# Convolution plus GDN kernel: who computes the first unit's bases, and a separate path for the last unit's squares, norms, scaling and stores

A Trainium2 kernel in raw Bass, reviewed for correctness before it was run.

## The reference

~~~python
import numpy as np
import jax
import jax.numpy as jnp
def _softmax(x, axis=-1):
    return jax.nn.softmax(x, axis=axis)
def _gelu(x):
    return jax.nn.gelu(x, approximate=True)
def _silu(x):
    return jax.nn.silu(x)
def _sigmoid(x):
    return jax.nn.sigmoid(x)
def _layernorm(x, axis=-1, eps=1e-05):
    m = jnp.mean(x, axis=axis, keepdims=True)
    v = jnp.var(x, axis=axis, keepdims=True)
    return (x - m) / jnp.sqrt(v + eps)
def _scatter_add(tgt, idx, src, axis=0):
    return tgt.at[idx].add(src)
def _segment_sum(src, seg, n):
    return jax.ops.segment_sum(src, seg, n)
kernel_name = 'mk_conv_seq_d2_conv_nchw192_r2_a106ce'
def setup_inputs(seed: int=0):
    np.random.seed(seed)
    _w = jnp.asarray
    def _rec_inputs():
        import jax
        import jax.numpy as jnp
        _gk = jax.random.key(seed)
        x = -4.65e-05 + 0.9999 * jax.random.normal(jax.random.fold_in(_gk, 1), (4, 96, 128, 128), jnp.float32)
        return x
    x = _rec_inputs()
    def _L0_conv_setup():
        import jax, jax.numpy as jnp
        import numpy as np
        DIM = 96
        K = 3
        RED = 4
        B, H, W = (4, 128, 128)
        EPS = 1e-05
        def _make_mask():
            m = np.ones((DIM, 1, K, K), np.float32)
            m[:, :, K // 2, K // 2:] = 0.0
            m[:, :, K // 2 + 1:] = 0.0
            return jnp.asarray(m)
        MASK = _make_mask()
        key = jax.random.key(seed)
        ks = jax.random.split(key, 4)
        r = DIM // RED
        return {'x': jax.random.normal(ks[0], (B, DIM, H, W), jnp.float32), 'w1': jax.random.normal(ks[1], (r, DIM), jnp.float32) * 0.05, 'gamma': jnp.ones((r,), jnp.float32), 'beta': jnp.zeros((r,), jnp.float32), 'running_mean': jnp.zeros((r,), jnp.float32), 'running_var': jnp.ones((r,), jnp.float32), 'w2': jax.random.normal(ks[2], (DIM * K * K, r), jnp.float32) * 0.05, 'b2': jnp.zeros((DIM * K * K,), jnp.float32), 'bias': jnp.zeros((DIM,), jnp.float32)}
    _L0_conv_all = _L0_conv_setup()
    _L0_conv_in = {k: v for k, v in _L0_conv_all.items() if k in ('w1', 'gamma', 'beta', 'running_mean', 'running_var', 'w2', 'b2', 'bias')}
    del _L0_conv_all
    def _L1_conv_setup():
        import jax, jax.numpy as jnp
        import numpy as np
        REPARAM_OFFSET = 2.0 ** (-18)
        PEDESTAL = REPARAM_OFFSET ** 2
        BETA_MIN = 1e-06
        BOUND_BETA = (BETA_MIN + PEDESTAL) ** 0.5
        BOUND_GAMMA = PEDESTAL ** 0.5
        INVERSE = False
        def _nn_init(v):
            return jnp.sqrt(jnp.maximum(v + PEDESTAL, PEDESTAL))
        def _nn_reparam(v, bound):
            return jnp.square(jnp.maximum(v, bound)) - PEDESTAL
        key = jax.random.key(seed)
        N, C, H, W = (4, 96, 128, 128)
        x = jax.random.normal(key, (N, C, H, W), dtype=jnp.float32)
        beta = _nn_init(jnp.ones((C,), dtype=jnp.float32))
        gamma = _nn_init(0.1 * jnp.eye(C, dtype=jnp.float32))
        return {'x': x, 'beta': beta, 'gamma': gamma}
    _L1_conv_all = _L1_conv_setup()
    _L1_conv_in = {k: v for k, v in _L1_conv_all.items() if k in ('beta', 'gamma')}
    del _L1_conv_all
    return {'x': x, 'L0_conv_w1': _L0_conv_in['w1'], 'L0_conv_gamma': _L0_conv_in['gamma'], 'L0_conv_beta': _L0_conv_in['beta'], 'L0_conv_running_mean': _L0_conv_in['running_mean'], 'L0_conv_running_var': _L0_conv_in['running_var'], 'L0_conv_w2': _L0_conv_in['w2'], 'L0_conv_b2': _L0_conv_in['b2'], 'L0_conv_bias': _L0_conv_in['bias'], 'L1_conv_beta': _L1_conv_in['beta'], 'L1_conv_gamma': _L1_conv_in['gamma']}
def reference(x, L0_conv_w1, L0_conv_gamma, L0_conv_beta, L0_conv_running_mean, L0_conv_running_var, L0_conv_w2, L0_conv_b2, L0_conv_bias, L1_conv_beta, L1_conv_gamma):
    import jax
    import jax.numpy as jnp
    def _L0_conv_ref(x, w1, gamma, beta, running_mean, running_var, w2, b2, bias):
        import jax, jax.numpy as jnp
        import numpy as np
        DIM = 96
        K = 3
        RED = 4
        B, H, W = (4, 128, 128)
        EPS = 1e-05
        def _make_mask():
            m = np.ones((DIM, 1, K, K), np.float32)
            m[:, :, K // 2, K // 2:] = 0.0
            m[:, :, K // 2 + 1:] = 0.0
            return jnp.asarray(m)
        MASK = _make_mask()
        b, c, h, w = x.shape
        pooled = x.mean(axis=(2, 3))
        t = pooled @ w1.T
        t = gamma * (t - running_mean) * jax.lax.rsqrt(running_var + EPS) + beta
        t = jax.nn.relu(t)
        wt = t @ w2.T + b2
        wt = wt.reshape(b * DIM, 1, K, K) * jnp.tile(MASK, (b, 1, 1, 1))
        out = jax.lax.conv_general_dilated(x.reshape(1, b * c, h, w), wt, window_strides=(1, 1), padding=((1, 1), (1, 1)), feature_group_count=b * DIM, dimension_numbers=('NCHW', 'OIHW', 'NCHW'))
        out = out + jnp.tile(bias, (b,))[None, :, None, None]
        return out.reshape(b, c, h, w)
    def _L1_conv_ref(x, beta, gamma):
        import jax, jax.numpy as jnp
        import numpy as np
        REPARAM_OFFSET = 2.0 ** (-18)
        PEDESTAL = REPARAM_OFFSET ** 2
        BETA_MIN = 1e-06
        BOUND_BETA = (BETA_MIN + PEDESTAL) ** 0.5
        BOUND_GAMMA = PEDESTAL ** 0.5
        INVERSE = False
        def _nn_init(v):
            return jnp.sqrt(jnp.maximum(v + PEDESTAL, PEDESTAL))
        def _nn_reparam(v, bound):
            return jnp.square(jnp.maximum(v, bound)) - PEDESTAL
        beta_eff = _nn_reparam(beta, BOUND_BETA)
        gamma_eff = _nn_reparam(gamma, BOUND_GAMMA)
        x2 = x * x
        denom_sq = jnp.einsum('nchw,ic->nihw', x2, gamma_eff)
        denom_sq = denom_sq + beta_eff[None, :, None, None]
        norm = jnp.sqrt(denom_sq) if INVERSE else jax.lax.rsqrt(denom_sq)
        return x * norm
    def _gn(v, G=32, eps=1e-05):
        B_, C_, H_, W_ = v.shape
        g = v.reshape(B_, G, C_ // G, H_, W_)
        m = jnp.mean(g, axis=(2, 3, 4), keepdims=True)
        s = jnp.var(g, axis=(2, 3, 4), keepdims=True)
        return ((g - m) / jnp.sqrt(s + eps)).reshape(v.shape)
    def _ln_c(v, eps=1e-06):
        m = jnp.mean(v, axis=1, keepdims=True)
        s = jnp.var(v, axis=1, keepdims=True)
        return (v - m) / jnp.sqrt(s + eps)
    def _ln_t(v, eps=1e-05):
        m = jnp.mean(v, axis=-1, keepdims=True)
        s = jnp.var(v, axis=-1, keepdims=True)
        return (v - m) / jnp.sqrt(s + eps)
    def _to_tokens(v):
        B_, C_, H_, W_ = v.shape
        return v.reshape(B_, C_, H_ * W_).transpose(0, 2, 1)
    def _from_tokens(t, like):
        B_, C_, H_, W_ = like.shape
        return t.transpose(0, 2, 1).reshape(B_, C_, H_, W_)
    x = _L0_conv_ref(x, L0_conv_w1, L0_conv_gamma, L0_conv_beta, L0_conv_running_mean, L0_conv_running_var, L0_conv_w2, L0_conv_b2, L0_conv_bias)
    x = _L1_conv_ref(x, L1_conv_beta, L1_conv_gamma)
    return x
_drawn_inputs = setup_inputs
def setup_inputs(seed=0):
    import zlib
    import numpy as np
    out = dict(_drawn_inputs(seed))
    spreads = {'L0_conv_gamma': (1.0, 0.6),
     'L0_conv_beta': (0.0, 0.1),
     'L0_conv_running_mean': (0.0, 0.1),
     'L0_conv_running_var': (1.0, 0.6),
     'L0_conv_b2': (0.0, 0.1),
     'L0_conv_bias': (0.0, 0.1),
     'L1_conv_beta': (1.0, 0.2)}
    factors = {'L0_conv_w1': 8.0, 'L1_conv_gamma': 5.155}
    for name, (base, spread) in spreads.items():
        noise = np.random.default_rng([zlib.crc32(name.encode()), seed]).standard_normal(out[name].shape)
        drawn = base * np.exp(spread * noise) if base else spread * noise
        out[name] = jnp.asarray(drawn.astype(out[name].dtype))
    for name, factor in factors.items():
        out[name] = (out[name] * factor).astype(out[name].dtype)
    return out
~~~

## The kernel before

This version passed the check below.

~~~python
from contextlib import ExitStack
import numpy as np
import concourse.bass as bass
from concourse import mybir
F32 = mybir.dt.float32
BF16 = mybir.dt.bfloat16
ALU = mybir.AluOpType
ACT = mybir.ActivationFunctionType
AX = mybir.AxisListType
BN_EPS = 1e-5
OFFSET = 2.0 ** -18
PEDESTAL = OFFSET ** 2
BETA_BOUND = (1e-6 + PEDESTAL) ** 0.5
GAMMA_BOUND = PEDESTAL ** 0.5
def steps(text):
    return tuple((w.rstrip("0123456789"), int(w[len(w.rstrip("0123456789")):] or 0)) for w in text.split())
ACT_STEPS = tuple(map(steps, (
    "rsqrt0 square2 base rsqrt1 rsqrt2 ahead0 pool2 rsqrt3 ahead1 pool3",
    "rsqrt0 square2 base rsqrt1 rsqrt2 ahead0 pool4 rsqrt3 ahead1 pool5",
    "rsqrt0 square2 base rsqrt1 rsqrt2 hidden taps ahead0 rsqrt3 ahead1",
    "rsqrt0 square2 base rsqrt1 rsqrt2 ahead0 pool0 rsqrt3 ahead1 pool1")))
PE_STEPS = tuple(map(steps, (
    "den0 den1 den2 next den3 after",
    "den0 den1 den2 next den3 after",
    "den0 den1 den2 hidden next taps den3 after",
    "den0 den1 den2 next den3 after")))
SP_STEPS = tuple(map(steps, (
    "store0 move0 store1 move1 store2 move2 late5 store3",
    "store0 move0 store1 move1 load0 store2 move2 load1 store3",
    "store0 move0 store1 move1 load2 store2 move2 store3",
    "store0 move0 store1 move1 load3 store2 move2 load4 store3")))
POOL_STEPS = tuple(map(steps, (
    "scale0 square3 scale1 scale2 scale3",
    "scale0 square3 scale1 scale2 scale3",
    "scale0 square3 scale1 scale2 scale3",
    "scale0 square3 scale1 scale2 scale3")))
PACK = (("w1", 72), ("w2", 384), ("bias", 3), ("bn", 4), ("beta", 1), ("gamma", 96))
SLOTS = 3
QUARTERS = 4
UP_LEFT, UP, UP_RIGHT, LEFT = range(4)
TAPS = 4
TAP_AT = {UP_LEFT: (0, 0), UP: (0, 1), UP_RIGHT: (0, 2), LEFT: (1, 0)}
def conv_gdn(nc, x, par, biasrow, out):
    B, C, H, W = x.shape
    QR = H // QUARTERS
    CD = C // SLOTS
    P = C + CD
    ROWS, COLS = QR + 1, W + 1
    UR = 8
    UNITS = QR // UR
    N = UR * W
    BANK = 512
    G = P // TAPS
    BIAS_PARTS = 3
    CUT = QR // 2
    PIECES = [(h, s) for h in range(2) for s in range(SLOTS)]
    ACT_SLOT, PE_SLOTS = 1, (0, 2)
    CONVS = UNITS * SLOTS
    NORMS = UNITS * QUARTERS
    assert P == 128 and N % BANK == 0 and UNITS % 2 == 0
    ctx = ExitStack()
    with ctx:
        def sb(name, shape, dt=F32):
            return ctx.enter_context(nc.sbuf_tensor(name, shape, dt))
        def sem(name):
            return ctx.enter_context(nc.semaphore(name))
        ximg = sb("ximg", [P, 2, SLOTS, ROWS * COLS])
        y = sb("y", [P, 2, SLOTS, N])
        yd = sb("yd", [C, 2, N])
        sq = sb("sq", [C, QUARTERS, N])
        norm = sb("norm", [C, QUARTERS, N])
        pool_out = sb("pool_out", [P, 2, (QR - CUT + 1) * COLS], BF16)
        part = sb("part", [P, len(PIECES) + 1])
        taps = sb("taps", [P, 2 * SLOTS * TAPS])
        diag = sb("diag", [P, 2, SLOTS, P])
        ident = sb("ident", [P, P])
        hid = sb("hid", [P, TAPS])
        bnw = sb("bnw", [P, 6])
        own_tap = sb("own_tap", [P, TAPS])
        beta_e = sb("beta_e", [C, 1])
        gam_e = sb("gam_e", [C, C])
        par_s = sb("par_s", [P, par.shape[1]])
        w1r = sb("w1r", [P, SLOTS, TAPS, G])
        bias_f = sb("bias_f", [BIAS_PARTS * 32, 2, SLOTS * P])
        bias_b = sb("bias_b", [BIAS_PARTS * 32, SLOTS * P], BF16)
        bias_p = sb("bias_p", [BIAS_PARTS * 32, SLOTS, P], BF16)
        ones = sb("ones", [BIAS_PARTS * 32, BANK], BF16)
        at = 0
        cols = {}
        for name, n in PACK:
            cols[name] = par_s[:, at:at + n]
            at += n
        w1_s = cols["w1"].rearrange("p (s r) -> p s r", s=SLOTS)
        w2_s = cols["w2"].rearrange("p (s m) -> p s m", s=SLOTS)
        bias_s, bnp, beta_s, gam_s = cols["bias"], cols["bn"], cols["beta"][0:C], cols["gamma"][0:C]
        R = w1_s.shape[2]
        warm = sb("warm", [P, 1])
        acc = ctx.enter_context(nc.psum_tensor("acc", [P, 2, N], F32))
        den = ctx.enter_context(nc.psum_tensor("den", [P, 2, N], F32))
        hid_ps = den[:, 1, 0:1]
        taps_ps = den[:, 1, BANK:BANK + SLOTS * TAPS]
        par_loaded = sem("par_loaded")
        x_loaded = [sem(f"x_loaded{i}") for i in range(len(PIECES))]
        pads_zeroed = sem("pads_zeroed")
        ones_set = sem("ones_set")
        setup = sem("setup")
        setup_own = sem("setup_own")
        bn_root = sem("bn_root")
        consts_ready = sem("consts_ready")
        pooled_act = sem("pooled_act")
        pooled_dve = sem("pooled_dve")
        hid_summed = sem("hid_summed")
        hid_normed = sem("hid_normed")
        hid_ready = sem("hid_ready")
        own_tap_written = sem("own_tap_written")
        taps_summed = sem("taps_summed")
        taps_ready = sem("taps_ready")
        diag_ready = sem("diag_ready")
        ident_ready = sem("ident_ready")
        ident_zeroed = sem("ident_zeroed")
        bias_zeroed = sem("bias_zeroed")
        bias_loaded = sem("bias_loaded")
        bias_split = sem("bias_split")
        based_act = sem("based_act")
        based_pe = sem("based_pe")
        tap_added = sem("tap_added")
        convolved = sem("convolved")
        d_moved = [sem(f"d_moved{i}") for i in range(2)]
        squared = sem("squared")
        squared_d = sem("squared_d")
        summed = sem("summed")
        normed = sem("normed")
        warmed = sem("warmed")
        scaled = sem("scaled")
        stored = [sem(f"stored{g}") for g in range(QUARTERS)]
        def conv_no(b, u, s):
            return b * CONVS + (u * SLOTS + s)
        def norm_no(b, u, g):
            return b * NORMS + (u * QUARTERS + g)
        def unit_no(b, u):
            return b * UNITS + u
        def act_bases(b, u):
            return unit_no(b, u) + 2
        def pe_bases(b, u, s):
            return unit_no(b, u) * len(PE_SLOTS) + PE_SLOTS.index(s)
        def diagonals(b, s):
            place = PE_SLOTS.index(s) if b else len(PE_SLOTS) - 1 - PE_SLOTS.index(s)
            return b * len(PE_SLOTS) + place + 1
        def above_zero(n):
            return not isinstance(n, int) or n > 0
        def img(b):
            if isinstance(b, int):
                return ximg[:, b % 2]
            return ximg[:, bass.ds(b % 2, 1)].rearrange("p o s n -> p (o s) n")
        def img_rows(b, s):
            return img(b)[:, s, :].rearrange("p (r c) -> p r c", c=COLS)
        def tap_in(b, u, s, tap):
            r, c = TAP_AT[tap]
            at = (r + u * UR) * COLS + c
            return img(b)[:, s, at:at + UR * COLS].rearrange("p (r c) -> p r c", c=COLS)[:, :, 0:W]
        def tap_w(b, s, tap):
            at = s * TAPS + tap
            if isinstance(b, int):
                at += (b % 2) * SLOTS * TAPS
                return taps[:, at:at + 1]
            return taps[:, bass.ds((b % 2) * (SLOTS * TAPS) + at, 1)]
        def piece_rows(h):
            return (0, CUT) if h == 0 else (CUT, ROWS)
        def in_rows(ap):
            return ap.rearrange("p (r c) -> p r c", c=W)
        def quarter(u, g):
            return y[0:C, u % 2, g] if g < SLOTS else yd[:, u % 2]
        def out_rows(b, u, g):
            r = g * QR + u * UR
            if isinstance(b, int):
                return out[b, :, r:r + UR, :].rearrange("c r w -> c (r w)")
            return out[bass.ds(b, 1), :, r:r + UR, :].rearrange("o c r w -> (o c) (r w)")
        def load_piece(sp, b, i):
            h, s = PIECES[i]
            r0, r1 = piece_rows(h)
            src = x[b] if isinstance(b, int) else x[bass.ds(b, 1)].rearrange("o c h w -> (o c) h w")
            top = max(r0, 1) if s == 0 else r0
            a = s * QR - 1
            sp.dma_start(img_rows(b, s)[0:C, top:r1, 1:COLS], src[:, a + top:a + r1, :]).then_inc(x_loaded[i], 16)
            a = SLOTS * QR - 1
            sp.dma_start(img_rows(b, s)[C:P, r0:r1, 1:COLS],
                         src[s * CD:(s + 1) * CD, a + r0:a + r1, :]).then_inc(x_loaded[i], 16)
        def move_d(sp, b, u, s):
            sp.wait_ge(convolved, conv_no(b, u, s) + 1)
            sp.dma_start(yd[s * CD:(s + 1) * CD, u % 2], y[C:P, u % 2, s]).then_inc(d_moved[u % 2], 16)
        def store(sp, b, u, g):
            sp.wait_ge(scaled, norm_no(b, u, g) + 1)
            sp.dma_start(out_rows(b, u, g), norm[:, g]).then_inc(stored[g], 16)
        def load_next(sp, b, i):
            h, s = PIECES[i]
            sp.wait_ge(convolved, conv_no(b, 2 * h + 1, s) + 1)
            sp.wait_ge(x_loaded[i], 32 * (b + 2))
            load_piece(sp, b + 2, i)
        def sp_unit(sp, b, u):
            nb, nu = (b, u + 1) if u < UNITS - 1 else (b + 1, 0)
            for what, g in SP_STEPS[u]:
                if what == "store":
                    store(sp, b, u, g)
                elif what == "move" and nb < B:
                    move_d(sp, nb, nu, g)
                elif what in ("load", "late"):
                    lb = b - 1 if what == "late" else b
                    if 0 <= lb < B - 2:
                        load_next(sp, lb, g)
        def first_rows(i, part_of):
            r0, r1 = piece_rows(PIECES[i][0])
            r0, mid = max(r0, 1), (r0 + r1) // 2
            return {"all": (r0, r1), "top": (r0, mid), "end": (mid, r1)}[part_of]
        def first_pool(engine, i, part_of):
            r0, r1 = first_rows(i, part_of)
            engine.wait_ge(x_loaded[i], 32)
            src = img(0)[:, PIECES[i][1], r0 * COLS:r1 * COLS]
            col = len(PIECES) if part_of == "end" else i
            if engine is nc.vector:
                nc.vector.reduce_sum(part[:, col:col + 1], src, AX.X).then_inc(pooled_dve, 1)
            else:
                k = [p[0] for p in POOL_ON_ACT].index(i)
                if k > 1:
                    engine.wait_ge(pooled_act, k - 1)
                nc.scalar.activation(pool_out[:, k % 2, 0:(r1 - r0) * COLS], src, ACT.Copy,
                                     accum_out=part[:, col:col + 1]).then_inc(pooled_act, 1)
        def pool_on_act(act, b, i, k):
            h, s = PIECES[i]
            r0, r1 = piece_rows(h)
            r0 = max(r0, 1)
            act.wait_ge(x_loaded[i], 32 * (b + 1))
            src = img(b)[:, s, r0 * COLS:r1 * COLS]
            n = (b - 1) * len(PIECES) + ACT_POOLS + k
            act.wait_ge(pooled_act, n - 1)
            nc.scalar.activation(pool_out[:, k % 2, 0:(r1 - r0) * COLS], src, ACT.Copy,
                                 accum_out=part[:, i:i + 1]).then_inc(pooled_act, 1)
        def hidden(act, b):
            act.wait_ge(hid_summed, b + 1)
            nc.scalar.activation(bnw[:, 5:6], hid_ps, ACT.Identity, bias=bnw[:, 1:2], scale=bnw[:, 0:1]).then_inc(hid_normed, 1)
            act.wait_ge(hid_normed, b + 1)
            nc.scalar.activation(hid[:, :], own_tap[:, :], ACT.Relu, scale=bnw[:, 5:6]).then_inc(hid_ready, 1)
        def read_taps(act, b):
            act.wait_ge(taps_summed, b + 1)
            if isinstance(b, int):
                dst = taps[:, (b % 2) * SLOTS * TAPS:(b % 2 + 1) * SLOTS * TAPS]
            else:
                dst = taps[:, bass.ds((b % 2) * (SLOTS * TAPS), SLOTS * TAPS)]
            nc.scalar.copy(dst, taps_ps).then_inc(taps_ready, 1)
            act.wait_ge(taps_ready, b + 1)
        def diagonal(act, b, s):
            dst = diag[:, b % 2, s] if isinstance(b, int) else diag[:, bass.ds(b % 2, 1), s].rearrange("p o m -> p (o m)")
            nc.scalar.activation(dst, ident[:, :], ACT.Copy, scale=tap_w(b, s, UP)).then_inc(diag_ready, 1)
        def base(act, b, u, s):
            n = conv_no(b, u, s)
            if above_zero(n - 1):
                act.wait_ge(tap_added, 2 * n - 2)
            nc.scalar.activation(in_rows(acc[:, n_parity(u, s)]), tap_in(b, u, s, UP), ACT.Identity,
                                 bias=bias_s[:, s:s + 1], scale=tap_w(b, s, UP)).then_inc(based_act, 1)
        def n_parity(u, s):
            return (u * SLOTS + s) % 2
        def square(act, b, u, g):
            if above_zero(unit_no(b, u)):
                act.wait_ge(summed, norm_no(b, u, g) - QUARTERS + 1)
            act.wait_ge(convolved, conv_no(b, u, g) + 1)
            nc.scalar.activation(sq[:, g], quarter(u, g), ACT.Square).then_inc(squared, 1)
        def d_count(b, u):
            return (b * (UNITS // 2) + (u // 2 + 1)) * (16 * SLOTS)
        def rsqrt(act, b, u, g):
            act.wait_ge(summed, norm_no(b, u, g) + 1)
            if above_zero(unit_no(b, u)):
                act.wait_ge(stored[g], unit_no(b, u) * 16)
            nc.scalar.activation(norm[:, g], den[0:C, g % 2], ACT.Abs_reciprocal_sqrt,
                                 bias=beta_e[:, 0:1]).then_inc(normed, 1)
        def act_unit(act, b, u, last, pools):
            nb, nu = (b, u + 1) if u < UNITS - 1 else (b + 1, 0)
            conv = not (last and u == UNITS - 1)
            for what, g in ACT_STEPS[u]:
                if what == "ahead" and conv:
                    square(act, nb, nu, g)
                elif what == "square":
                    square(act, b, u, g)
                elif what == "rsqrt":
                    rsqrt(act, b, u, g)
                elif what == "base" and conv:
                    base(act, nb, nu, ACT_SLOT)
                elif what == "pool" and pools:
                    pool_on_act(act, b + 2 if u == UNITS - 1 else b + 1, g, g)
                elif last:
                    continue
                elif what == "hidden":
                    hidden(act, b + 1)
                elif what == "taps":
                    read_taps(act, b + 1)
                    for s in PE_SLOTS:
                        diagonal(act, b + 1, s)
        def hidden_sums(pe, b):
            if b == 0:
                order = [(0, pooled_act, 1), (2, pooled_act, 2), (1, pooled_dve, 1), (4, pooled_act, 3),
                         (3, pooled_dve, 2), (5, pooled_act, 4), (len(PIECES), pooled_dve, 3)]
            else:
                order = [(i, pooled_act, ACT_POOLS + b * len(PIECES)) for i in range(len(PIECES))]
                pe.wait_ge(normed, norm_no(b - 1, TAPS_UNIT, 1) + 1)
            for k, (i, pooled, n) in enumerate(order):
                if b == 0 or k == 0:
                    pe.wait_ge(pooled, n)
                ins = nc.tensor.matmul(hid_ps, w1r[:, (i % len(PIECES) % SLOTS if i < len(PIECES) else SLOTS - 1)].rearrange("p t g -> p (t g)"), part[:, i:i + 1],
                                       start=k == 0, stop=k == len(order) - 1)
                if b == 0 and i == 1:
                    for _ in range(WAKING):
                        nc.tensor.matmul(den[0:P, 0, 0:BANK], bias_p[:, 0], ones[:, :], start=True, stop=True)
            ins.then_inc(hid_summed, 1)
        def tap_sums(pe, b):
            pe.wait_ge(hid_ready, b + 1)
            for s in range(SLOTS):
                at = BANK + s * TAPS
                ins = nc.tensor.matmul(den[:, 1, at:at + TAPS], w2_s[:, s], hid[:, :], start=True, stop=True)
            ins.then_inc(taps_summed, 1)
        def base_on_pe(pe, b, u, s):
            n = conv_no(b, u, s)
            pe.wait_ge(diag_ready, diagonals(b, s))
            if above_zero(n - 1):
                pe.wait_ge(tap_added, 2 * n - 2)
            rows = BANK // W
            src = tap_in(b, u, s, UP)
            for j in range(N // BANK):
                dst = acc[:, n_parity(u, s), j * BANK:(j + 1) * BANK]
                nc.tensor.matmul(dst, diag[:, b % 2, s], src[:, j * rows:(j + 1) * rows], start=True, stop=False)
                ins = nc.tensor.matmul(dst, bias_p[:, s], ones[:, :], start=False, stop=True)
            ins.then_inc(based_pe, 1)
        def denominators(pe, b, u, g, last=False):
            n = norm_no(b, u, g)
            if g < SLOTS:
                pe.wait_ge(squared, unit_no(b, u) * SLOTS + g + 1)
            else:
                pe.wait_ge(squared_d, unit_no(b, u) + 1)
            if above_zero(n - 1):
                pe.wait_ge(normed, n - 1)
            if not last and (u, g) == (TAPS_UNIT, 3):
                pe.wait_ge(taps_ready, b + 2)
            if n == 1:
                pe.wait_ge(taps_ready, 1)
            for j in range(0, N, BANK):
                ins = nc.tensor.matmul(den[0:C, g % 2, j:j + BANK], gam_e[:, :], sq[:, g, j:j + BANK], start=True, stop=True)
            ins.then_inc(summed, 1)
        def pe_unit(pe, b, u, last):
            nb, nu = (b, u + 1) if u < UNITS - 1 else (b + 1, 0)
            fb, fu = (nb, nu + 1) if nu < UNITS - 1 else (nb + 1, 0)
            for what, g in PE_STEPS[u]:
                if what == "den":
                    denominators(pe, b, u, g, last)
                elif what == "hidden" and not last:
                    hidden_sums(pe, b + 1)
                elif what == "taps" and not last:
                    tap_sums(pe, b + 1)
                elif what == "next" and nb < B:
                    base_on_pe(pe, nb, nu, PE_SLOTS[1])
                elif what == "after" and fb < B:
                    base_on_pe(pe, fb, fu, PE_SLOTS[0])
        def n_scaled(b, u, s):
            return norm_no(b, u, s) - 2 * QUARTERS + 1
        def sums(b, u, s):
            return in_rows(acc[:, n_parity(u, s)])
        def blocks_y(u, s):
            return in_rows(y[:, u % 2, s])
        def tap_up_left(dve, b, u, s):
            if (b, u, s) == (0, 0, 0):
                dve.wait_ge(based_act, 1)
            elif s == ACT_SLOT:
                dve.wait_ge(based_act, act_bases(b, u))
            else:
                dve.wait_ge(based_pe, pe_bases(b, u, s))
            if (u, s) == (0, 0):
                dve.wait_ge(taps_ready, b + 1)
            nc.vector.scalar_tensor_tensor(out=sums(b, u, s), in0=tap_in(b, u, s, UP_LEFT), scalar=tap_w(b, s, UP_LEFT),
                                           in1=sums(b, u, s), op0=ALU.mult, op1=ALU.add).then_inc(tap_added, 1)
        def tap_up_right(dve, b, u, s):
            dve.wait_ge(tap_added, 2 * conv_no(b, u, s) + 1)
            if unit_no(b, u) >= 2:
                dve.wait_ge(scaled, n_scaled(b, u, s))
                dve.wait_ge(d_moved[u % 2], d_count(b, u) - 16 * SLOTS)
            nc.vector.scalar_tensor_tensor(out=blocks_y(u, s), in0=tap_in(b, u, s, UP_RIGHT), scalar=tap_w(b, s, UP_RIGHT),
                                           in1=sums(b, u, s), op0=ALU.mult, op1=ALU.add).then_inc(tap_added, 1)
        def tap_left(dve, b, u, s):
            dve.wait_ge(tap_added, 2 * conv_no(b, u, s) + 2)
            nc.vector.scalar_tensor_tensor(out=blocks_y(u, s), in0=tap_in(b, u, s, LEFT), scalar=tap_w(b, s, LEFT),
                                           in1=blocks_y(u, s), op0=ALU.mult, op1=ALU.add).then_inc(convolved, 1)
        def square_d(pool, b, u):
            pool.wait_ge(d_moved[u % 2], d_count(b, u))
            nc.gpsimd.tensor_tensor(sq[:, SLOTS], quarter(u, SLOTS), quarter(u, SLOTS), ALU.mult).then_inc(squared_d, 1)
        def scale(pool, b, u, g):
            pool.wait_ge(normed, norm_no(b, u, g) + 1)
            nc.gpsimd.tensor_tensor(norm[:, g], quarter(u, g), norm[:, g], ALU.mult).then_inc(scaled, 1)
        WAKING = 14
        TAPS_UNIT = UNITS - 2
        POOL_ON_ACT = ((0, "all"), (2, "all"), (4, "all"), (5, "top"))
        POOL_ON_DVE = ((1, "all"), (3, "all"), (5, "end"))
        ACT_POOLS, DVE_POOLS = len(POOL_ON_ACT), len(POOL_ON_DVE)
        block = ctx.enter_context(nc.Block())
        @block.sync
        def _(sp):
            sp.wait_ge(pads_zeroed, 1)
            for i in range(len(PIECES)):
                load_piece(sp, 0, i)
            for i in range(len(PIECES)):
                sp.wait_ge(x_loaded[i], 32)
                load_piece(sp, 1, i)
            for s in range(SLOTS):
                move_d(sp, 0, 0, s)
            for b in range(B):
                for u in range(UNITS):
                    sp_unit(sp, b, u)
            for g in range(QUARTERS):
                sp.wait_ge(stored[g], 16 * UNITS * B)
        @block.scalar
        def _(act):
            act.dma_start(par_s[:, :], par[:, :]).then_inc(par_loaded, 16)
            act.wait_ge(bias_zeroed, 1)
            for i in range(BIAS_PARTS):
                act.dma_start(bias_f[32 * i:32 * i + 1, 0], biasrow[:, :]).then_inc(bias_loaded, 16)
            act.wait_ge(ones_set, 1)
            nc.scalar.activation(warm[:, :], warm[:, :], ACT.Abs_reciprocal_sqrt).then_inc(warmed, 1)
            act.wait_ge(setup, 1)
            nc.scalar.activation(bnw[:, 3:4], bnw[:, 2:3], ACT.Abs_reciprocal_sqrt).then_inc(bn_root, 1)
            for i, part_of in POOL_ON_ACT:
                first_pool(act, i, part_of)
            act.wait_ge(own_tap_written, TAPS + 1)
            act.wait_ge(consts_ready, 1)
            hidden(act, 0)
            act.wait_ge(ident_ready, 1)
            read_taps(act, 0)
            base(act, 0, 0, 0)
            diagonal(act, 0, PE_SLOTS[1])
            base(act, 0, 0, ACT_SLOT)
            diagonal(act, 0, PE_SLOTS[0])
            pool_on_act(act, 1, 0, 0)
            pool_on_act(act, 1, 1, 1)
            square(act, 0, 0, 0)
            square(act, 0, 0, 1)
            for u in range(UNITS - 1):
                act_unit(act, 0, u, False, True)
            with act.Fori(1, B - 1) as b:
                act_unit(act, b - 1, UNITS - 1, False, True)
                for u in range(UNITS - 1):
                    act_unit(act, b, u, False, True)
            act_unit(act, B - 2, UNITS - 1, False, False)
            for u in range(UNITS):
                act_unit(act, B - 1, u, True, False)
        @block.tensor
        def _(pe):
            pe.wait_ge(consts_ready, 1)
            pe.wait_ge(bias_split, 1)
            hidden_sums(pe, 0)
            tap_sums(pe, 0)
            base_on_pe(pe, 0, 0, PE_SLOTS[1])
            base_on_pe(pe, 0, 1, PE_SLOTS[0])
            for b in range(B):
                for u in range(UNITS):
                    pe_unit(pe, b, u, b == B - 1)
        @block.vector
        def _(dve):
            nc.vector.memset(warm[:, :], 1.0).then_inc(ones_set, 1)
            nc.vector.memset(w1r[:, :], 0.0)
            nc.vector.memset(ones[:, :], 1.0)
            nc.vector.memset(bias_f[:, :], 0.0).then_inc(bias_zeroed, 1)
            dve.wait_ge(par_loaded, 16)
            nc.vector.tensor_scalar(bnw[:, 2:3], bnp[:, 3:4], BN_EPS, None, ALU.add).then_inc(setup, 1)
            step = [0]
            def chained(ins):
                step[0] += 1
                ins.then_inc(setup_own, 1)
                dve.wait_ge(setup_own, step[0])
            chained(nc.vector.tensor_scalar(gam_s, gam_s, GAMMA_BOUND, None, ALU.max))
            chained(nc.vector.tensor_tensor(gam_e[:, :], gam_s, gam_s, ALU.mult))
            chained(nc.vector.tensor_scalar(gam_e[:, :], gam_e[:, :], PEDESTAL, None, ALU.subtract))
            chained(nc.vector.tensor_scalar(beta_s, beta_s, BETA_BOUND, None, ALU.max))
            chained(nc.vector.tensor_tensor(beta_e[:, :], beta_s, beta_s, ALU.mult))
            chained(nc.vector.tensor_scalar(beta_e[:, :], beta_e[:, :], PEDESTAL, None, ALU.subtract))
            for t in range(TAPS):
                chained(nc.vector.tensor_copy(w1r[:, :, t, 0:R], w1_s))
            dve.wait_ge(bn_root, 1)
            v, r, q = bnw[:, 2:3], bnw[:, 3:4], bnw[:, 4:5]
            for _ in range(2):
                chained(nc.vector.tensor_tensor(q, r, r, ALU.mult))
                chained(nc.vector.tensor_tensor(q, q, v, ALU.mult))
                chained(nc.vector.tensor_scalar(q, q, -0.5, 1.5, ALU.mult, ALU.add))
                chained(nc.vector.tensor_tensor(r, r, q, ALU.mult))
            chained(nc.vector.tensor_tensor(r, r, bnp[:, 0:1], ALU.mult))
            chained(nc.vector.tensor_tensor(q, r, bnp[:, 2:3], ALU.mult))
            chained(nc.vector.tensor_tensor(bnw[:, 1:2], bnp[:, 1:2], q, ALU.subtract))
            nc.vector.tensor_scalar(bnw[:, 0:1], r, 1.0 / (H * W), None, ALU.mult).then_inc(consts_ready, 1)
            dve.wait_ge(bias_loaded, 16 * BIAS_PARTS)
            b_at, rest, part_b = bias_f[:, 0], bias_f[:, 1], bias_b[:, :]
            for i in range(BIAS_PARTS):
                chained(nc.vector.tensor_copy(part_b, b_at))
                row = slice(32 * i, 32 * i + 32)
                chained(nc.vector.tensor_copy(bias_p[row].rearrange("p s m -> p (s m)"), bias_b[row]))
                chained(nc.vector.tensor_tensor(rest, b_at, part_b, ALU.subtract))
                chained(nc.vector.tensor_copy(b_at, rest))
            nc.vector.tensor_copy(rest[:, 0:1], b_at[:, 0:1]).then_inc(bias_split, 1)
            for i, part_of in POOL_ON_DVE:
                first_pool(dve, i, part_of)
            blocks = [(b, u, s) for b in range(B) for u in range(UNITS) for s in range(SLOTS)]
            for n, block_n in enumerate(blocks):
                tap_up_left(dve, *block_n)
                if n:
                    tap_left(dve, *blocks[n - 1])
                tap_up_right(dve, *block_n)
            tap_left(dve, *blocks[-1])
        @block.gpsimd
        def _(pool):
            nc.gpsimd.memset(ximg[:, :, :, :].rearrange("p b s (r c) -> p (b s r) c", c=COLS)[:, :, 0:1], 0.0)
            nc.gpsimd.memset(ximg[0:C, :, 0, 1:COLS], 0.0).then_inc(pads_zeroed, 1)
            nc.gpsimd.memset(ident[:, :], 0.0).then_inc(ident_zeroed, 1)
            nc.gpsimd.memset(own_tap[:, :], 0.0).then_inc(own_tap_written, 1)
            for t in range(TAPS):
                pool.wait_ge(own_tap_written, t + 1)
                nc.gpsimd.memset(own_tap[t * G:(t + 1) * G, t:t + 1], 1.0).then_inc(own_tap_written, 1)
            pool.wait_ge(own_tap_written, TAPS + 1)
            pool.wait_ge(ident_zeroed, 1)
            nc.gpsimd.affine_select(out=ident[:, :], in_=ident[:, :], compare_op=ALU.not_equal, fill=1.0, base=0,
                                    pattern=[[-1, P]], channel_multiplier=1).then_inc(ident_ready, 1)
            with pool.Fori(0, B) as b:
                for u in range(UNITS):
                    for what, g in POOL_STEPS[u]:
                        if what == "scale":
                            scale(pool, b, u, g)
                        else:
                            square_d(pool, b, u)
_OUT = (4, 96, 128, 128)
def kernel(x, L0_conv_w1, L0_conv_gamma, L0_conv_beta, L0_conv_running_mean, L0_conv_running_var, L0_conv_w2,
           L0_conv_b2, L0_conv_bias, L1_conv_beta, L1_conv_gamma):
    import concourse.bacc as bacc
    from concourse.bass_utils import run_bass_kernel_spmd
    w1t, w2, gammat = np.asarray(L0_conv_w1).T, np.asarray(L0_conv_w2), np.asarray(L1_conv_gamma).T
    C, R = w1t.shape
    CD, G, taps = C // SLOTS, 128 // TAPS, w2.reshape(C, -1, R)
    def by_slots(a):
        return np.stack([np.concatenate([a, a[s * CD:(s + 1) * CD]]) for s in range(SLOTS)], 1)
    w2_rows = np.zeros((TAPS, G, C), np.float32)
    w2_rows[:, :R] = taps[:, :TAPS].transpose(1, 2, 0)
    w2_rows[:, R] = np.asarray(L0_conv_b2).reshape(C, -1)[:, :TAPS].T
    bn = np.zeros((TAPS, G, 4), np.float32)
    for i, a in enumerate((L0_conv_gamma, L0_conv_beta, L0_conv_running_mean, L0_conv_running_var)):
        bn[:, :R, i] = np.asarray(a)
    bn[:, R, 1] = 1.0
    bias = by_slots(np.asarray(L0_conv_bias).reshape(-1, 1))
    fields = {
        "w1": by_slots(w1t).reshape(128, -1),
        "w2": by_slots(w2_rows.reshape(128, C).T).transpose(2, 1, 0).reshape(128, -1),
        "bias": bias.reshape(128, SLOTS),
        "bn": bn.reshape(128, 4),
        "beta": np.pad(np.asarray(L1_conv_beta).reshape(-1, 1), ((0, CD), (0, 0))),
        "gamma": np.pad(gammat, ((0, CD), (0, 0))),
    }
    arrays = {
        "x": np.ascontiguousarray(x),
        "par": np.ascontiguousarray(np.concatenate([fields[name] for name, _ in PACK], 1)),
        "biasrow": np.ascontiguousarray(bias.reshape(128, SLOTS).T.reshape(1, -1)),
    }
    nc = bacc.Bacc("TRN2", target_bir_lowering=False, num_devices=1)
    aps = {n: nc.dram_tensor(f"in_{n}", a.shape, F32, kind="ExternalInput").ap() for n, a in arrays.items()}
    out = nc.dram_tensor("out_y", _OUT, F32, kind="ExternalOutput").ap()
    conv_gdn(nc, out=out, **aps)
    r = run_bass_kernel_spmd(nc, [{f"in_{n}": a for n, a in arrays.items()}], core_ids=[0])
    return r.results[0]["out_y"]
~~~

## The change

The change shortens both ends of the pipeline. At the start, ScalarE computes all three base sums of the first unit, so the first convolutions no longer wait for a diagonal matrix and a TensorE pass; the semaphore formulas for bases and diagonals are renumbered to match. At the end, VectorE, idle after its last tap, takes over the scaling of the last unit from GpSimd. The last unit's fourth quarter is squared, summed, normalised, scaled and stored in two halves of one bank each, so these stages overlap.

~~~diff
--- before.py
+++ after.py
@@ -131,22 +131,23 @@
         summed = sem("summed")
         normed = sem("normed")
         warmed = sem("warmed")
         scaled = sem("scaled")
+        last_squared = sem("last_squared")
+        last_summed = sem("last_summed")
+        last_normed = sem("last_normed")
+        last_scaled = sem("last_scaled")
         stored = [sem(f"stored{g}") for g in range(QUARTERS)]
         def conv_no(b, u, s):
             return b * CONVS + (u * SLOTS + s)
         def norm_no(b, u, g):
             return b * NORMS + (u * QUARTERS + g)
         def unit_no(b, u):
             return b * UNITS + u
         def act_bases(b, u):
-            return unit_no(b, u) + 2
+            return unit_no(b, u) + SLOTS
         def pe_bases(b, u, s):
-            return unit_no(b, u) * len(PE_SLOTS) + PE_SLOTS.index(s)
-        def diagonals(b, s):
-            place = PE_SLOTS.index(s) if b else len(PE_SLOTS) - 1 - PE_SLOTS.index(s)
-            return b * len(PE_SLOTS) + place + 1
+            return (unit_no(b, u) - 1) * len(PE_SLOTS) + PE_SLOTS.index(s) + 1
         def above_zero(n):
             return not isinstance(n, int) or n > 0
         def img(b):
             if isinstance(b, int):
@@ -190,8 +191,15 @@
             sp.dma_start(yd[s * CD:(s + 1) * CD, u % 2], y[C:P, u % 2, s]).then_inc(d_moved[u % 2], 16)
         def store(sp, b, u, g):
             sp.wait_ge(scaled, norm_no(b, u, g) + 1)
             sp.dma_start(out_rows(b, u, g), norm[:, g]).then_inc(stored[g], 16)
+        def last_stores(sp):
+            for g in range(SLOTS):
+                sp.wait_ge(last_scaled, g + 1)
+                sp.dma_start(out_rows(B - 1, UNITS - 1, g), norm[:, g]).then_inc(stored[g], 16)
+            for h, cols in enumerate(HALVES):
+                sp.wait_ge(last_scaled, SLOTS + h + 1)
+                sp.dma_start(out_rows(B - 1, UNITS - 1, SLOTS)[:, cols], norm[:, SLOTS, cols]).then_inc(stored[SLOTS], 16)
         def load_next(sp, b, i):
             h, s = PIECES[i]
             sp.wait_ge(convolved, conv_no(b, 2 * h + 1, s) + 1)
             sp.wait_ge(x_loaded[i], 32 * (b + 2))
@@ -262,8 +270,17 @@
             if above_zero(unit_no(b, u)):
                 act.wait_ge(summed, norm_no(b, u, g) - QUARTERS + 1)
             act.wait_ge(convolved, conv_no(b, u, g) + 1)
             nc.scalar.activation(sq[:, g], quarter(u, g), ACT.Square).then_inc(squared, 1)
+        def last_d(act):
+            act.wait_ge(d_moved[(UNITS - 1) % 2], d_count(B - 1, UNITS - 1))
+            for cols in HALVES:
+                nc.scalar.activation(sq[:, SLOTS, cols], quarter(UNITS - 1, SLOTS)[:, cols], ACT.Square).then_inc(last_squared, 1)
+            act.wait_ge(stored[SLOTS], unit_no(B - 1, UNITS - 1) * 16)
+            for h, cols in enumerate(HALVES):
+                act.wait_ge(last_summed, h + 1)
+                nc.scalar.activation(norm[:, SLOTS, cols], den[0:C, 1, cols], ACT.Abs_reciprocal_sqrt,
+                                     bias=beta_e[:, 0:1]).then_inc(last_normed, 1)
         def d_count(b, u):
             return (b * (UNITS // 2) + (u // 2 + 1)) * (16 * SLOTS)
         def rsqrt(act, b, u, g):
             act.wait_ge(summed, norm_no(b, u, g) + 1)
@@ -278,8 +295,10 @@
                 if what == "ahead" and conv:
                     square(act, nb, nu, g)
                 elif what == "square":
                     square(act, b, u, g)
+                elif what == "rsqrt" and last and (u, g) == (UNITS - 1, SLOTS):
+                    last_d(act)
                 elif what == "rsqrt":
                     rsqrt(act, b, u, g)
                 elif what == "base" and conv:
                     base(act, nb, nu, ACT_SLOT)
@@ -316,9 +335,9 @@
                 ins = nc.tensor.matmul(den[:, 1, at:at + TAPS], w2_s[:, s], hid[:, :], start=True, stop=True)
             ins.then_inc(taps_summed, 1)
         def base_on_pe(pe, b, u, s):
             n = conv_no(b, u, s)
-            pe.wait_ge(diag_ready, diagonals(b, s))
+            pe.wait_ge(diag_ready, b * len(PE_SLOTS) + PE_SLOTS.index(s) + 1)
             if above_zero(n - 1):
                 pe.wait_ge(tap_added, 2 * n - 2)
             rows = BANK // W
             src = tap_in(b, u, s, UP)
@@ -341,13 +360,20 @@
                 pe.wait_ge(taps_ready, 1)
             for j in range(0, N, BANK):
                 ins = nc.tensor.matmul(den[0:C, g % 2, j:j + BANK], gam_e[:, :], sq[:, g, j:j + BANK], start=True, stop=True)
             ins.then_inc(summed, 1)
+        def last_denominators(pe):
+            pe.wait_ge(normed, norm_no(B - 1, UNITS - 1, 1) + 1)
+            for h, cols in enumerate(HALVES):
+                pe.wait_ge(last_squared, h + 1)
+                nc.tensor.matmul(den[0:C, 1, cols], gam_e[:, :], sq[:, SLOTS, cols], start=True, stop=True).then_inc(last_summed, 1)
         def pe_unit(pe, b, u, last):
             nb, nu = (b, u + 1) if u < UNITS - 1 else (b + 1, 0)
             fb, fu = (nb, nu + 1) if nu < UNITS - 1 else (nb + 1, 0)
             for what, g in PE_STEPS[u]:
-                if what == "den":
+                if what == "den" and (b, u, g) == (B - 1, UNITS - 1, SLOTS):
+                    last_denominators(pe)
+                elif what == "den":
                     denominators(pe, b, u, g, last)
                 elif what == "hidden" and not last:
                     hidden_sums(pe, b + 1)
                 elif what == "taps" and not last:
@@ -362,10 +388,10 @@
             return in_rows(acc[:, n_parity(u, s)])
         def blocks_y(u, s):
             return in_rows(y[:, u % 2, s])
         def tap_up_left(dve, b, u, s):
-            if (b, u, s) == (0, 0, 0):
-                dve.wait_ge(based_act, 1)
+            if (b, u) == (0, 0):
+                dve.wait_ge(based_act, s + 1)
             elif s == ACT_SLOT:
                 dve.wait_ge(based_act, act_bases(b, u))
             else:
                 dve.wait_ge(based_pe, pe_bases(b, u, s))
@@ -389,9 +415,16 @@
             nc.gpsimd.tensor_tensor(sq[:, SLOTS], quarter(u, SLOTS), quarter(u, SLOTS), ALU.mult).then_inc(squared_d, 1)
         def scale(pool, b, u, g):
             pool.wait_ge(normed, norm_no(b, u, g) + 1)
             nc.gpsimd.tensor_tensor(norm[:, g], quarter(u, g), norm[:, g], ALU.mult).then_inc(scaled, 1)
-        WAKING = 14
+        WAKING = 11
+        def pool_unit(pool, b, u):
+            for what, g in POOL_STEPS[u]:
+                if what == "scale":
+                    scale(pool, b, u, g)
+                else:
+                    square_d(pool, b, u)
+        HALVES = (slice(0, N // 2), slice(N // 2, N))
         TAPS_UNIT = UNITS - 2
         POOL_ON_ACT = ((0, "all"), (2, "all"), (4, "all"), (5, "top"))
         POOL_ON_DVE = ((1, "all"), (3, "all"), (5, "end"))
         ACT_POOLS, DVE_POOLS = len(POOL_ON_ACT), len(POOL_ON_DVE)
@@ -406,12 +439,13 @@
                 load_piece(sp, 1, i)
             for s in range(SLOTS):
                 move_d(sp, 0, 0, s)
             for b in range(B):
-                for u in range(UNITS):
+                for u in range(UNITS - 1 if b == B - 1 else UNITS):
                     sp_unit(sp, b, u)
+            last_stores(sp)
             for g in range(QUARTERS):
-                sp.wait_ge(stored[g], 16 * UNITS * B)
+                sp.wait_ge(stored[g], 16 * (UNITS * B + (1 if g == SLOTS else 0)))
         @block.scalar
         def _(act):
             act.dma_start(par_s[:, :], par[:, :]).then_inc(par_loaded, 16)
             act.wait_ge(bias_zeroed, 1)
@@ -427,12 +461,12 @@
             act.wait_ge(consts_ready, 1)
             hidden(act, 0)
             act.wait_ge(ident_ready, 1)
             read_taps(act, 0)
-            base(act, 0, 0, 0)
-            diagonal(act, 0, PE_SLOTS[1])
-            base(act, 0, 0, ACT_SLOT)
-            diagonal(act, 0, PE_SLOTS[0])
+            for s in range(SLOTS):
+                base(act, 0, 0, s)
+            for s in PE_SLOTS:
+                diagonal(act, 0, s)
             pool_on_act(act, 1, 0, 0)
             pool_on_act(act, 1, 1, 1)
             square(act, 0, 0, 0)
             square(act, 0, 0, 1)
@@ -450,9 +484,8 @@
             pe.wait_ge(consts_ready, 1)
             pe.wait_ge(bias_split, 1)
             hidden_sums(pe, 0)
             tap_sums(pe, 0)
-            base_on_pe(pe, 0, 0, PE_SLOTS[1])
             base_on_pe(pe, 0, 1, PE_SLOTS[0])
             for b in range(B):
                 for u in range(UNITS):
                     pe_unit(pe, b, u, b == B - 1)
@@ -505,8 +538,19 @@
                 if n:
                     tap_left(dve, *blocks[n - 1])
                 tap_up_right(dve, *block_n)
             tap_left(dve, *blocks[-1])
+            u = UNITS - 1
+            for g in range(SLOTS):
+                dve.wait_ge(normed, norm_no(B - 1, u, g) + 1)
+                if g == SLOTS - 1:
+                    dve.wait_ge(convolved, conv_no(B - 1, u, g) + 1)
+                nc.vector.tensor_tensor(norm[:, g], quarter(u, g), norm[:, g], ALU.mult).then_inc(last_scaled, 1)
+            dve.wait_ge(d_moved[u % 2], d_count(B - 1, u))
+            for h, cols in enumerate(HALVES):
+                dve.wait_ge(last_normed, h + 1)
+                nc.vector.tensor_tensor(norm[:, SLOTS, cols], quarter(u, SLOTS)[:, cols], norm[:, SLOTS, cols],
+                                        ALU.mult).then_inc(last_scaled, 1)
         @block.gpsimd
         def _(pool):
             nc.gpsimd.memset(ximg[:, :, :, :].rearrange("p b s (r c) -> p (b s r) c", c=COLS)[:, :, 0:1], 0.0)
             nc.gpsimd.memset(ximg[0:C, :, 0, 1:COLS], 0.0).then_inc(pads_zeroed, 1)
@@ -518,15 +562,13 @@
             pool.wait_ge(own_tap_written, TAPS + 1)
             pool.wait_ge(ident_zeroed, 1)
             nc.gpsimd.affine_select(out=ident[:, :], in_=ident[:, :], compare_op=ALU.not_equal, fill=1.0, base=0,
                                     pattern=[[-1, P]], channel_multiplier=1).then_inc(ident_ready, 1)
-            with pool.Fori(0, B) as b:
+            with pool.Fori(0, B - 1) as b:
                 for u in range(UNITS):
-                    for what, g in POOL_STEPS[u]:
-                        if what == "scale":
-                            scale(pool, b, u, g)
-                        else:
-                            square_d(pool, b, u)
+                    pool_unit(pool, b, u)
+            for u in range(UNITS - 1):
+                pool_unit(pool, B - 1, u)
 _OUT = (4, 96, 128, 128)
 def kernel(x, L0_conv_w1, L0_conv_gamma, L0_conv_beta, L0_conv_running_mean, L0_conv_running_var, L0_conv_w2,
            L0_conv_b2, L0_conv_bias, L1_conv_beta, L1_conv_gamma):
     import concourse.bacc as bacc
~~~

## The check

The check is the build for the chip, then a run in the instruction-level simulator with its race detector on. The run must end, and the outputs must be finite and agree with the reference within bounds. The ways it can end:

A. it passes
B. a data race: two accesses to the same memory (SBUF, PSUM or DRAM) that nothing orders, a PSUM bank conflict among them
C. a semaphore race: a wait that different increments can meet, or an increment or clear that is not ordered with a wait and can change what the wait sees
D. deadlock or hang: instructions wait on each other for ever, whether the build finds the cycle, the simulator stops, or the run times out
E. NaN or inf turns up in an output or on the way
F. wrong values: finite, but they differ from the reference by more than the check allows
G. a read of memory that was never written or still holds another tile's data, or an access out of bounds
H. the build refuses the kernel: no space, an operand or instruction that the hardware rules do not allow, or a check of the builder such as low-precision accumulation
I. the chip stops the program with an error

## The review, before the run

Sizes: UNITS = 4, SLOTS = 3, N = 1024, B = 4, so the last unit is number 15, its convolutions are 45 to 47 and its norms 60 to 63.

**Start, `based_act`.** ScalarE posts 1, 2, 3 for the three slots of unit 0, and `tap_up_left` waits `s + 1`. Each later unit adds one. Unit 1 needs 4, and `unit_no(b, u) + SLOTS` gives 4.

**Start, `based_pe`.** The first TensorE base is now (0,1,0), then (0,1,2), (0,2,0), (0,2,2), (0,3,0), (0,3,2), (1,0,0). `pe_bases` gives 1 to 7 in that order.

**Diagonals.** ScalarE posts slot 0 then slot 2, both in the prologue and after `read_taps`. The wait `b * len(PE_SLOTS) + PE_SLOTS.index(s) + 1` fits every batch.

**`acc` reuse at the start.** `base(0,0,2)` writes `acc[:, 0]` and waits `tap_added >= 2`, which is the up-right read of convolution 0. That read needs only `based_act >= 1` and `taps_ready`, so there is no cycle. TensorE's (0,1,0) writes `acc[:, 1]` after `tap_added >= 4`, which depends on no TensorE base. Input image piece 2 of `base(0,0,2)` is waited on directly by ScalarE's first pools; piece 1 is ordered through `pooled_dve`, TensorE and `hid_summed`.

**GpSimd's trips.** Three loop trips of four units plus three units make 15 units: `scaled` reaches 60 and `squared_d` 15. The largest waits left are 60 in `store(3,2,3)`, 55 in `tap_up_right`, and 15 in `denominators(3,2,3)`. `normed` and `summed` stop at 63, and nothing waits for 64.

**`sq[:, 3]` at the end.** ScalarE overwrites it in `last_d`. Its last reader is the matmul of (3,2,3); ScalarE passed `summed >= 60` in `rsqrt(3,2,3)` earlier in its own stream. GpSimd's write precedes that matmul through `squared_d`.

**`yd[:, 1]`.** Eight odd units of three moves give 8 × 48 = 384, which is `d_count(3, 3)`. The moves are issued in `sp_unit(3, 2)`, which still runs. ScalarE and VectorE both wait for the full total.

**`den[:, 1]`.** `last_denominators` waits `normed >= 62`, the read by `rsqrt(3,3,1)`, the same bound as before. Each half is 512 fp32, exactly one bank. The Trainium skill's "PSUM — Partial Sum Buffer" says a starting matmul clears its whole bank and that engines collide per bank and quadrant. TensorE filling half 1 while ScalarE reads half 0 touches two different banks, and `rsqrt(3,3,2)` reads `den[:, 0]`.

**`norm`.** `rsqrt` for quarters 0 to 2, and `last_d` for quarter 3, wait `stored[g] >= 240`, 15 earlier stores. VectorE scales after `normed >= 61, 62, 63` or `last_normed >= 1, 2`. `y` is VectorE's own output: quarters 0 and 1 are ordered through `convolved`, square, matmul, rsqrt and `normed`; quarter 2 also has an explicit `convolved >= 48`.

**Stores.** `last_scaled` runs 1 to 5, and the waits are 1, 2, 3, 4, 5. `stored[0..2]` end at 256 and `stored[3]` at 16 × 17 = 272. Two half stores share `stored[3]`, but the only later wait needs both in full, and ScalarE's 240 was passed before either was issued. Their DRAM ranges are disjoint.

**Skipped work.** `sp_unit(3, 3)` held only stores: its moves have `nb == B` and its loads fail `lb < B - 2`.

**Deadlock at the end.** The moves wait on `convolved` up to 48 and on stores of unit 14. Neither needs `last_d` or VectorE's tail.

**Builder and operands.** `HALVES` and `pool_unit` are defined before the block bodies run; `cols` is local wherever it is a loop variable. The two VectorE inputs both start at partition 0. `WAKING` changes only how many scratch matmuls run.

**Numerics.** Slot 2 of unit 0 now takes its bias in fp32 on ScalarE, which is no worse than the split bf16 bias.

The least trusted place is `last_d` with `last_denominators`, where three engines share one quarter in halves; every count there closes.

Chances: A 93, B 2.5, C 1, D 1.5, E 0.3, F 0.7, G 0.3, H 0.5, I 0.2.

Forecast: A.

## The result

The version passed the check.

## Which parts matter

Each of these was run through the same check:

- the change without its part at lines 454 to 528 (from `base_on_pe(pe, 0, 0, PE_SLOTS[1])`) of the kernel before: failed with a data race ("PsumBankConflict: PSUM bank conflict (core 0): PE WRITE(acc) and the earlier DVE WRITE(acc) both use PSUM bank 0, partitions 0-31, and nothing orders them: the earlier instruction is DVE instruction #49 and engine PE is only synchronized with DVE instructions through #45. Two engines may not access one 2048-byte PSUM bank within the same 32-partition quadrant at the same time, reads included and whether or not their bytes overlap (here partitions 0-127 on DVE and 0-127 on PE): the bank is one single-ported RAM per partition and the hardware does not arbi")

## Why

**Start of the pipeline, the place the run decides.** ScalarE now writes all three first bases with `base(act, 0, 0, s)`. The removal of `base_on_pe(pe, 0, 0, PE_SLOTS[1])` from TensorE's stream is the other half of that move. The run without the part at lines 454 to 528 kept that call and failed on PSUM bank 0.

The numbers in its message fit. VectorE has 43 instructions before its first tap: 4 memsets, 1 for `setup`, 21 chained, 1 for `consts_ready`, 12 for the bias, 1 for `bias_split` and 3 pools. Counted from one, `tap_up_right` of (0,0,0) is #45 and `tap_up_left` of (0,0,2) is #49.

The stray call is convolution n = 2. Its wait is `pe.wait_ge(tap_added, 2 * n - 2)`, that is 2, which #45 posts. So TensorE is synchronised only through #45 and may write `acc[:, 0]` while #49 updates it in place. `diag_ready` does not order it after #49 either.

With the call gone, TensorE's first base is (0,1,0) in `acc[:, 1]`. It waits for `tap_added` 4, the up-right read of convolution 1. ScalarE's `base(0,0,2)` waits for 2, and #49 waits for `based_act` 3, so base and tap in `acc[:, 0]` alternate.

**Counters.** The waits moved with the work. `pe_bases` gives 1 for (0,1,0), the first remaining TensorE base. With the stray call still posting, that wait could have been met by the wrong base; this is read from the code. `act_bases` gives 4 for unit 1, after three first-unit bases. Diagonals are now posted slot 0 then slot 2 in every batch, as the wait `b * len(PE_SLOTS) + PE_SLOTS.index(s) + 1` needs.

**Last unit, PSUM.** `last_denominators` waits for `normed` 62, the read of `den[:, 1]` by `rsqrt(3,3,1)`. Each half is 512 fp32. The Trainium skill's "PSUM — Partial Sum Buffer" gives a bank exactly that size and keeps engines apart per bank and quadrant. TensorE may therefore fill half 1 while ScalarE reads half 0. With these waits, two pieces that shared a bank would have had nothing to order TensorE's write of one after ScalarE's read of the other (not run).

**Last unit, SBUF.** ScalarE writes `sq[:, 3]` after it passed `summed` 60, the last reader. It writes `norm[:, 3]` after `stored[SLOTS]` 240, which is 15 stores. VectorE scales quarters 0 to 2 after `normed` 61, 62 and 63, and the halves after `last_normed` 1 and 2. Both `last_d` and VectorE wait for all 384 of `d_moved[1]`.

**Hand-over of the scaling.** GpSimd runs 3 × 4 + 3 = 15 units. Had it kept the sixteenth, two engines would scale quarters 0 to 2 in place, and its scale of quarter 3 would wait for a `normed` 64 that nothing posts (not run by itself). The stores wait for `last_scaled` 1 to 5, and `stored[3]` must reach 16 × 17 = 272.

**Not settled.** The left-out part also covered VectorE's tail and GpSimd's trips. Its run stopped at the start, so it says nothing about those two. No run takes out the end of the pipeline or `WAKING` separately; the end's safety rests on the full pass and on the counts above, that of `WAKING` on the full pass.

## On a chip

The simulator pass does not show timing or results on silicon; no run on a chip is shown. The two half stores share `stored[SLOTS]`, and the Trainium skill's "DMA: Bandwidth & Descriptors" warns that transfers in flight on one semaphore can fill each other's count; here the only later wait asks for the full 272, so by the code it needs both to land.

## The review in hindsight

The forecast was right. For the start, the deciding step was "The first TensorE base is now (0,1,0)", followed by numbering the posts of `based_pe` against `pe_bases` and working out `acc` reuse from `tap_added`.

One question was left out, which the forecast did not need. The review counted the new order but never asked what the removed `base_on_pe(pe, 0, 0, PE_SLOTS[1])` would do beside ScalarE's `base(0,0,2)`. The same numbers answer it: n = 2 waits for `tap_added` 2, while the in-place `tap_up_left` of (0,0,2) comes four VectorE instructions later. It named `last_d` with `last_denominators` as the least trusted place; the only run with a part left out failed at the start instead, and no run tests that end alone.

## What to carry to other kernels

When a stage moves from one engine to another, check that the old engine's call is gone and that every counter formula which numbered it has moved too. A leftover producer can write the buffer behind a wait that covers the previous reader but not the new owner's consumer; here that was a PSUM bank conflict with that consumer. When one tile is split so that stages overlap in PSUM, check that each piece ends on a bank boundary.
